# A change to a kernel

A Trainium2 kernel in Tile. Each change is traced through the code before it is run; then its result is given, and at the end why.

## The inputs

From the reference program:

~~~python
kernel_name = 'mk_cond_seq_d1_seqx_r2_4bd396'
~~~

The reference program's inputs, by name, type and shape:

~~~text
x: float32 [8, 1024, 512]
cond_1024: float32 [8, 512]
L0_cond_Wqkv: float32 [512, 1536]
L0_cond_Wproj: float32 [512, 512]
L0_cond_bproj: float32 [512]
L0_cond_W1: float32 [512, 2048]
L0_cond_b1: float32 [2048]
L0_cond_W2: float32 [2048, 512]
L0_cond_b2: float32 [512]
L0_cond_g1: float32 [512]
L0_cond_be1: float32 [512]
L0_cond_g2: float32 [512]
L0_cond_be2: float32 [512]
L0_cond_Wada: float32 [512, 3072]
L0_cond_bada: float32 [3072]
~~~

## The kernel

This version passes the check below. Parts that the changes do not touch are left out, as marked.

~~~python
from contextlib import ExitStack
import concourse.bass as bass
import concourse.tile as tile
from concourse import mybir
from concourse.bass import ts
from concourse.masks import make_causal_mask, make_identity
from concourse._compat import with_exitstack
F32 = mybir.dt.float32
BF16 = mybir.dt.bfloat16
AF = mybir.ActivationFunctionType
ALU = mybir.AluOpType
AX = mybir.AxisListType
PSUM = bass.MemoryType.PSUM
H = 16
EPS = 1e-5
MASKED = -1e30
@with_exitstack
def kernel_body(
    ctx: ExitStack,
    tc: tile.TileContext,
    x: bass.AP,
    cond: bass.AP,
# ... lines 23 to 36 left out
):
    nc = tc.nc
    B, T, D = x.shape
    HD = W1.shape[1]
    P = 128
    hd = D // H
    scale = float(hd) ** -0.5
    TB = 512
    NTT = TB // P
    NHALF = T // TB
    NC = D // P
    NF = HD // P
    HPG = P // hd
    NMOD = 6 * NC
    NQ = HD // D
    HB = D // 2
    RING = 8
    const = ctx.enter_context(tc.tile_pool(name="const", bufs=1))
    wp = ctx.enter_context(tc.tile_pool(name="wp", bufs=RING))
    kvp = ctx.enter_context(tc.tile_pool(name="kvp", bufs=3))
    act = ctx.enter_context(tc.tile_pool(name="act", bufs=2))
    xrp = ctx.enter_context(tc.tile_pool(name="xrp", bufs=2))
    pp = ctx.enter_context(tc.tile_pool(name="pp", bufs=1))
    rowp = ctx.enter_context(tc.tile_pool(name="rowp", bufs=1))
    tmp = ctx.enter_context(tc.tile_pool(name="tmp", bufs=2))
    small = ctx.enter_context(tc.tile_pool(name="small", bufs=2))
    kept = ctx.enter_context(tc.tile_pool(name="kept", bufs=1, space=bass.MemoryType.DRAM))
    ps_st = ctx.enter_context(tc.tile_pool(name="ps_st", bufs=1, space=PSUM))
    ps_po = ctx.enter_context(tc.tile_pool(name="ps_po", bufs=1, space=PSUM))
    ps_l = ctx.enter_context(tc.tile_pool(name="ps_l", bufs=1, space=PSUM))
    ctx.enter_context(tc.manual_schedule())
    blocks = [(b, h) for b in range(B) for h in range(NHALF)]
    NB = len(blocks)
# ... lines 70 to 73 left out
    NEVER = float("inf")
    SYNC, PIPE, SWITCH, TABLE = 100, 250, 150, 1283
    COLUMN = 0.84
    ISSUE, BEGIN, LAND = 425, 1000, 1200
    table = [None]
    spent = [0.0]
    def due(reads=(), writes=()):
        t = 0.0
        for k in reads:
            t = max(t, written.get(k, 0.0))
        for k in writes:
            t = max(t, left.get(k, 0.0))
        return t
    def note(engine, ns, reads=(), writes=(), port=False):
        start = max(now[engine], due(reads, writes))
        if port:
            start = max([start] + [b for a, b in pool_spans if a <= start < b])
        end = start + ns
        now[engine] = end
        if engine == "POOL":
            pool_spans.append((start, end))
            del pool_spans[:-16]
        for k in reads:
            left[k] = max(left.get(k, 0.0), end + SYNC)
        for k in writes:
            written[k] = end + SYNC
        return end
    def note_dma(ns, reads=(), writes=(), after=0.0):
        begun = max(now["SP"], due(reads, ()), after)
        now["SP"] = begun + ISSUE
        now["DMA"] = max(begun + BEGIN, now["DMA"]) + ns
        for k in writes:
            written[k] = now["DMA"] + LAND
    def note_pe(ns, form, reads=(), writes=()):
        now["PE"] = max(now["PE"], due(reads, writes))
        if shape[0] != form:
            shape[0] = form
            now["PE"] += SWITCH
        note("PE", ns, reads)
        spent[0] += ns
        for k in writes:
            written[k] = now["PE"] + PIPE
    def note_act(ns, func, reads=(), writes=()):
        if func is not None and table[0] != func:
            table[0] = func
            ns += TABLE
        note("ACT", ns, reads, writes)
    def sooner(reads, writes, dve, act):
        t = due(reads, writes)
        return "DVE" if max(now["DVE"], t) + dve <= max(now["ACT"], t) + act else "ACT"
    margin = [1500]
    def either(out, a, b, op, reads, writes):
        n = 1
        for d in out.shape[1:]:
            n *= d
        on_dve, on_pool = 60 + 1.24 * n, 120 + 2.28 * n
        t = due(reads, writes)
        if max(now["DVE"], t) + on_dve + margin[0] < max(now["POOL"], t) + on_pool:
            nc.vector.tensor_tensor(out, a, b, op)
            note("DVE", on_dve, reads, writes, port=True)
        else:
            nc.gpsimd.tensor_tensor(out, a, b, op)
            note("POOL", on_pool, reads, writes)
    banks = [ps_l.tile([P, TB], F32, tag=f"l{i}", name=f"bank_{i}") for i in range(3)]
    live = [False] * len(banks)
    BANK = "a bank"
    def bank_at():
        free = [left.get(("l", i), 0.0) for i in range(3) if not live[i]]
        return min(free, default=NEVER)
    def lin_bank():
        i = min(
            (i for i in range(3) if not live[i]),
            key=lambda i: left.get(("l", i), 0.0),
        )
        live[i] = True
        return i
    def copy_out(dst, bank, src, writes=(), last=True):
        key = ("l", bank)
        if sooner([key], writes, 690, 585) == "DVE":
            nc.vector.tensor_copy(dst, src)
            note("DVE", 690, [key], writes)
        else:
            nc.scalar.copy(dst, src)
            note_act(585, None, [key], writes)
        live[bank] = not last
    def combine_out(out, bank, src, other, reads=(), writes=(), op=ALU.add, last=True):
        ready = due([("l", bank)], writes)
        if op is ALU.add and out is not other and max(now["DVE"], ready) > max(now["ACT"], ready) + 3500:
            nc.scalar.copy(out, src)
            note_act(585, None, [("l", bank)], writes)
            either(out, out, other, op, [*reads, *writes], writes)
        else:
            nc.vector.tensor_tensor(out, src, other, op)
            note("DVE", 690, [("l", bank), *reads], writes)
        live[bank] = not last
    def matmul(ps, lhsT, rhs, start, stop, reads=(), bank=None):
        for j in range(HPG):
            r = slice(j * hd, (j + 1) * hd)
            columns = lhsT[:, r] if len(lhsT.shape) == 2 else lhsT[:, j, :]
            nc.tensor.matmul(
                ps[r, :], columns, rhs, start=start, stop=stop, skip_group_check=True
            )
        n = 1
        for d in rhs.shape[1:]:
            n *= d
        note_pe(2 * COLUMN * n, "columns", reads, [] if bank is None else [("l", bank)])
    MM = 853
    TR = 108
    def rows_of(w, i, k):
        r0 = (i * NC + k) * P
        return w[r0 : r0 + P, :]
    def quarter(w, i, kh, fh):
        r0, f0 = kh * HB, i * D + fh * HB
        if w is W2:
            r0, f0 = kh * (HD // 2) + i * HB, fh * HB
        return w[r0 : r0 + HB, f0 : f0 + HB].rearrange("(k p) n -> p k n", p=P)
    def mlp_steps(n):
        return [("u", n, i) for i in range(NQ)] + [("d", n, part) for part in range(4)]
# ... lines 192 to 233 left out
    def source_of(step):
        kind = step[0]
        if kind == "u":
            return W1, step[-1]
        return column_source[kind]
    ORDER = ("A11", "A12", "S2", "S1", "S3", "S4", "A22")
    DOWN_ORDER = (("A11", "S1"), ("S4", "A12"), ("S2",), ("S3", "A22"))
    AT = {"A11": (0, 0), "A12": (1, 0), "A22": (1, 1)}
    FULL = {"A11": (0, 0), "A12": (1, 0), "A21": (0, 1), "A22": (1, 1)}
    RAW = ((0, 0), (1, 0), (0, 1), (1, 1))
    GATES = {"a": (2, bproj), "m": (5, b2)}
    def raw_step(step):
        return step[0] in ("k", "q", "v") and step[1] == 0
# ... lines 247 to 274 left out
    def planned_time(w):
        parts = sum(8 * MM * len(DOWN_ORDER[step[2]]) for step in plan[w] if step[0] == "d")
        return parts + sum(costs.get(step[0], 0) for step in plan[w])
    ring, used, taken = [], set(), [0]
    freed = {}
    def fetch():
        while len(ring) < len(order) and (len(ring) < RING or len(ring) - RING in used):
# ... lines 282 to 286 left out
            w = wp.tile([P, D], F32, tag="w", name=f"w_{i}")
            note_dma(680, [], [("w", i)], freed.get(i - RING, 0.0) + 300)
            if len(at) == 4:
                nc.sync.dma_start(w.rearrange("p (k n) -> p k n", n=HB), quarter(*at))
            elif is_sum:
                nc.sync.dma_start(w, kept_sums[id(at[0]), at[1], at[2]])
            else:
                nc.sync.dma_start(w, rows_of(*at))
            ring.append(w)
    def take(count):
        i = taken[0]
        taken[0] += count
        return list(range(i, taken[0]))
    def piece(i):
        fetch()
        assert len(ring) > i
        return ring[i]
    def release(*indices):
        used.update(indices)
        for i in indices:
            freed.setdefault(i, now["PE"])
        fetch()
    def halves(i):
        return piece(i).rearrange("p (k n) -> p k n", n=HB)
    cond_sb = tmp.tile([P, TB], F32, tag="y", name="cond_sb")[:B, :]
    nc.sync.dma_start(cond_sb, cond)
    vecs = [(g1, NC), (be1, NC), (g2, NC), (be2, NC), (bproj, NC), (b2, NC), (b1, NF), (bada, NMOD)]
    n_rows = sum(n for _, n in vecs)
    rows = tmp.tile([P, TB], F32, tag="y", name="rows")[:n_rows, :P]
    at, r0 = [], 0
    for v, n in vecs:
        nc.scalar.dma_start(rows[r0 : r0 + n, :], v.rearrange("(c p) -> c p", p=P))
        at.append(r0)
        r0 += n
    O_G1, O_BE1, O_G2, O_BE2, O_BPROJ, O_B2, O_B1, O_BADA = at
    by_pe = {"a0", "a1", "m0", "m1", f"m{NB - 2}", f"m{NB - 1}"}
    Q = P // NTT
    def hat_tile(key):
        return tmp.tile([P, NTT, D], F32, tag="hat", name=f"hat_{key}", bufs=1)
    def load_x(n):
        b, h = blocks[n]
        rows = hat_tile(f"a{n}")
        written["hat free"] = NEVER
        for t in range(NTT):
            some = x[b, h * TB + t * P : h * TB + (t + 1) * P, :]
            if f"a{n}" in by_pe:
                nc.sync.dma_start(rows[:, t, :], some)
            else:
                nc.sync.dma_start(rows[ts(t, Q), :, :], some.rearrange("(t i) d -> i t d", i=Q))
            note_dma(3600, [], [("x", f"a{n}")])
        return rows
    x_pre = {0: load_x(0)}
    fetch()
    ident = const.tile([P, P], F32, tag="ident", name="ident")
    make_identity(nc, ident)
    mask = const.tile([P, P], F32, tag="mask", name="mask")
    make_causal_mask(nc, mask, MASKED)
    eps = const.tile([P, 1], F32, tag="eps", name="eps")
    nc.gpsimd.memset(eps, EPS)
    ones = const.tile([P, hd], F32, tag="ones", name="ones")
    nc.gpsimd.memset(ones, 1.0)
    minus_half = const.tile([P, NTT], F32, tag="minus_half", name="minus_half")
    nc.gpsimd.memset(minus_half, -0.5)
    minus_ones = const.tile([P, P], BF16, tag="minus_ones", name="minus_ones")
    nc.gpsimd.memset(minus_ones, -1.0)
    mcols = const.tile([P, NTT, P], BF16, tag="mcols", name="mcols")
    nc.gpsimd.memset(mcols, 0.0)
    ident_b = const.tile([P, P], BF16, tag="ident_b", name="ident_b")
    nc.vector.tensor_copy(ident_b, ident)
    cond_act = tmp.tile([P, TB], F32, tag="top", name="cond_act", bufs=1)[:B, :]
    nc.scalar.activation(cond_act, cond_sb, AF.Silu)
    warm = const.tile([P, 1], F32, tag="warm", name="warm")
    nc.scalar.activation(warm, eps, AF.Sqrt)
    table[0] = "sqrt"
    pc = banks[0][:, : NC * B].rearrange("p (c b) -> p c b", b=B)
    for c in range(NC):
        nc.tensor.transpose(pc[:, c, :], cond_act[:, ts(c, P)], ident[:B, :B])
    condT = const.tile([P, NC, B], F32, tag="condT", name="condT")
    nc.vector.tensor_copy(condT, pc)
    pcols = banks[1][:, :n_rows]
    nc.tensor.transpose(pcols, rows, ident[:n_rows, :n_rows])
    cols = const.tile([P, n_rows], F32, tag="cols", name="cols")
    nc.vector.tensor_copy(cols, pcols)
    modT = const.tile([P, NMOD, B], F32, tag="modT", name="modT")
    def modulation(i):
        at = take(4)
        fetch()
        if len(ring) <= at[-1]:
            yield [tail_key[0]], []
        part = {kf: halves(j) for kf, j in zip(RAW, at)}
        yield [("w", i) for i in at], [BANK]
        bank = lin_bank()
        pm = banks[bank][:, : NC * B].rearrange("p (c b) -> p c b", b=B)
        for c in range(NC):
            for k in range(NC):
                w = part[k // 2, c // 2][:, k % 2, ts(c % 2, P)]
                matmul(pm[:, c, :], w, condT[:, k, :], k == 0, k == NC - 1, [("w", i) for i in at], bank)
                note("PE", 90)
                yield [], []
        release(*at)
        combine_out(
            modT[:, ts(i, NC), :],
            bank,
            pm,
            cols[:, O_BADA + i * NC : O_BADA + (i + 1) * NC].unsqueeze(2).to_broadcast([P, NC, B]),
        )
    def half(i, size):
        return slice(i * size, (i + 1) * size)
    def spread(o):
        return cols[:, o : o + NC].unsqueeze(2).to_broadcast([P, NC, B])
    def norm_columns(name, shift_at, gain_at, o_g, o_b):
        gain = const.tile([P, NC, B], F32, tag=f"gain{name}", name=f"gain{name}")
        shift = const.tile([P, NC, B], F32, tag=f"shift{name}", name=f"shift{name}")
        one_plus = small.tile([P, NC, B], F32, tag="onep", name=f"onep{name}")
        nc.vector.tensor_scalar(one_plus, modT[:, ts(gain_at, NC), :], 1.0, None, ALU.add)
        nc.vector.tensor_tensor(gain, one_plus, spread(o_g), ALU.mult)
        nc.vector.tensor_tensor(shift, one_plus, spread(o_b), ALU.mult)
        nc.vector.tensor_tensor(shift, shift, modT[:, ts(shift_at, NC), :], ALU.add)
        return gain, shift
    columns_of = {}
    gate_rows = {}
    kept_rows = {}
    def gates(kind):
        i, bias = GATES[kind]
        at = take(4)
# ... lines 412 to 415 left out
        b_gate = tmp.tile([P, D], F32, tag="y", name=f"b_gate_{kind}")[:B, :]
        b_out = tmp.tile([P, D], F32, tag="y", name=f"b_out_{kind}")[:B, :]
        nc.sync.dma_start(b_gate, bada[i * D : (i + 1) * D].unsqueeze(0).to_broadcast([B, D]))
        nc.sync.dma_start(b_out, bias.unsqueeze(0).to_broadcast([B, D]))
        note_dma(200)
        note_dma(200)
        yield [("w", i) for i in at], [BANK]
        bank = lin_bank()
        ps = banks[bank][:B, :]
        for fh in range(2):
            for k in range(NC):
                if fh + k:
                    yield [], []
                nc.tensor.matmul(
                    ps[:, half(fh, HB)], condT[:, k, :], part[k // 2, fh][:, k % 2, :],
                    start=fh + k == 0, stop=k == NC - 1, skip_group_check=True,
# ... lines 432 to 437 left out
        for name, row in ((f"g{kind}", b_gate), (f"gb{kind}", b_out)):
            kept_rows[name] = kept.tile([B, D], F32, tag=f"kept_{name}", name=f"kept_{name}")
            nc.sync.dma_start(kept_rows[name], row)
            note_dma(200, [("gate", kind)])
    def gate_broadcasts(b, kind):
        name = f"g{kind}"
        row = rowp.tile([P, D], F32, tag=f"row{name}", name=f"row_{name}_{b}")
        nc.sync.dma_start(row, kept_rows[name][b : b + 1, :].to_broadcast([P, D]))
        gate_rows[name] = row
        note_dma(900, [], [("row", name)])
    def bias_row(n, kind):
        b = blocks[n][0]
        row = rowp.tile([P, D], F32, tag="rowgb", name=f"row_gb{kind}_{n}")
        nc.sync.dma_start(row, kept_rows[f"gb{kind}"][b : b + 1, :].to_broadcast([P, D]))
        gate_rows[f"gb{kind}"] = row
        note_dma(900, ["rowgb free"], [("row", f"gb{kind}", n)])
    jobs = []
    def add_job(job, reads, first=False):
        at = sum(1 for other in jobs if other[2]) if first else len(jobs)
        jobs.insert(at, (job, reads, first))
    def run_jobs(everything=False):
        while jobs and (
            everything or (now["DVE"] <= now["PE"] and due(jobs[0][1]) <= now["PE"])
        ):
            jobs.pop(0)[0]()
    act_jobs = []
    def run_act_jobs(everything=False):
        while act_jobs and (
            everything or (min(now["ACT"], now["DVE"]) <= now["PE"] + 1500 and due(act_jobs[0][1]) <= now["PE"])
        ):
            act_jobs.pop(0)[0]()
    pool_jobs = []
    def run_pool_jobs(everything=False):
        while pool_jobs and (
            everything or (now["POOL"] <= now["PE"] and due(pool_jobs[0][1]) <= now["PE"])
        ):
            pool_jobs.pop(0)[0]()
    excursions = []
    alone = [True]
    def excursion(job, reads, first=False):
        if alone[0]:
            job()
        else:
            excursions.insert(0 if first else len(excursions), (job, reads))
    def run_excursions(limit=None):
        n = len(excursions) if limit is None else min(limit, len(excursions))
        for _ in range(n):
            excursions.pop(0)[0]()
    def hurry():
        while jobs and due(jobs[0][1]) <= now["PE"] + 500:
            jobs.pop(0)[0]()
        while act_jobs and due(act_jobs[0][1]) <= now["PE"] + 500:
            act_jobs.pop(0)[0]()
        while excursions and due(excursions[0][1]) <= now["PE"] + 500:
            excursions.pop(0)[0]()
    hats = {}
    def normalize(tiles, key, sources):
# ... lines 495 to 497 left out
        mv = small.tile([P, NTT, 2], F32, tag="mv", name=f"mv_{key}")
        rstd = small.tile([P, NTT], F32, tag="rstd", name=f"rstd_{key}")
        offset = small.tile([P, NTT], F32, tag="offset", name=f"offset_{key}")
        def statistics(t):
            st = small.tile([P, nc.vector.BN_STATS_DIM], F32, tag="st", name=f"st_{key}_{t}")
# ... lines 503 to 515 left out
        def root():
            nc.scalar.activation(rstd, mv[:, :, 1], AF.Sqrt, bias=eps)
            note_act(300, "sqrt", [("mv", key)], [("rstd", key)])
            nc.vector.reciprocal(rstd, rstd)
            nc.vector.scalar_tensor_tensor(offset, mv[:, :, 0], -1.0, rstd, ALU.mult, ALU.mult)
            note("DVE", 360, [("rstd", key)], [("rstd", key)], port=True)
        def power():
            nc.gpsimd.tensor_scalar(rstd, mv[:, :, 1], EPS, None, ALU.add)
            nc.gpsimd.tensor_tensor(rstd, rstd, minus_half, ALU.pow)
            nc.gpsimd.tensor_scalar(offset, mv[:, :, 0], -1.0, None, ALU.mult)
            nc.gpsimd.tensor_tensor(offset, offset, rstd, ALU.mult)
            note("POOL", 1500, [("mv", key)], [("rstd", key)])
        to = [None]
        def apply_tile(t):
# ... lines 530 to 538 left out
            else:
                nc.scalar.activation(
                    xh, xt, AF.Identity, bias=offset[:, t : t + 1], scale=rstd[:, t : t + 1]
                )
                note_act(800, None, reads, writes)
        for t in range(NTT):
            add_job(lambda t=t: statistics(t), [sources[t]], key[0] == "m")
    def normalize_tile(xt, key, t, source):
        mv = small.tile([P, 2], F32, tag="mv1", name=f"mv_{key}_{t}")
        rstd = small.tile([P, 1], F32, tag="rstd1", name=f"rstd_{key}_{t}")
        offset = small.tile([P, 1], F32, tag="offset1", name=f"offset_{key}_{t}")
        st = small.tile([P, nc.vector.BN_STATS_DIM], F32, tag="st", name=f"st_{key}_{t}")
        nc.vector.bn_stats(st, xt)
        nc.vector.bn_aggr(mv, st)
        note("DVE", 850, [source], [("mv", key, t)])
        nc.scalar.activation(rstd, mv[:, 1:2], AF.Sqrt, bias=eps)
        note_act(300, "sqrt", [("mv", key, t)], [("rstd", key, t)])
        written["hat", key, t] = NEVER
        def apply():
            nc.vector.reciprocal(rstd, rstd)
            nc.vector.scalar_tensor_tensor(offset, mv[:, 0:1], -1.0, rstd, ALU.mult, ALU.mult)
            note("DVE", 360, [("rstd", key, t)], [("rstd", key, t)], port=True)
            if t == 0:
                hats[key] = hat_tile(key)
            nc.scalar.activation(hats[key][:, t, :], xt, AF.Identity, bias=offset, scale=rstd)
            note_act(800, None, [("rstd", key, t)], [("hat", key, t)])
        return apply
    def turn(key, rows, xm):
        small_blocks = xm.rearrange("p c n -> p (c n)")
        by_tile = small_blocks.rearrange("p (m h t i) -> p h m t i", m=NTT, h=NC, t=NTT)
        written["blocks", key] = NEVER
        def turn_tile(t):
            into = by_tile[:, :, :, t, :]
            nc.vector.transpose(into, rows[:, t, :].rearrange("p (h m i) -> p h m i", m=NTT, i=Q))
            done = [("blocks", key)] if t == NTT - 1 else []
            note("DVE", 620, [("hat", key, t)], done)
        for t in range(NTT):
            add_job(lambda t=t: turn_tile(t), [("hat", key, t)], key[0] == "m")
        yield [("blocks", key)], []
        held = kept.tile([P, NTT * D], F32, tag=f"held_{turns[0] % 2}", name=f"held_{key}")
        turns[0] += 1
        nc.sync.dma_start(held, small_blocks)
        note_dma(2600, [("blocks", key)], [("held", key)])
        yield [("held", key)], []
        for m in range(NTT):
            some = held[:, ts(m, D)].rearrange("(a i) d -> i a d", i=Q)
            nc.sync.dma_start(rows[ts(m, Q), :, :], some)
            note_dma(1250, [("held", key)], [("turned", key)])
        yield [("turned", key)], []
    HOLDING = 8000
    turns = [0]
    def modulated(key, gain, shift, b, guards):
        for t in ("B11", "B21", "B22", "T1", "T2", "T3", "T4"):
            written[key, t] = NEVER
        turned = key not in by_pe
        if turned:
            yield [*(("hat", key, t) for t in range(NTT)), *guards], []
        else:
            yield [("hat", key, 0), *guards], [BANK]
        got = hats.pop(key)
        xm = act.tile([P, NC, TB], F32, tag="xm", name=f"xm_{key}")
        sums = act.tile([P, 3, 2, HB], F32, tag="t", name=f"t_{key}")
        one, two = slice(0, 2), slice(2, 4)
        left_half, right_half = slice(0, HB), slice(HB, TB)
        part = {
            "B11": xm[:, one, left_half],
# ... lines 605 to 612 left out
        at = {t: (key, t) for t in part}
        if turned:
            yield from turn(key, got, xm)
        for c in range(NC):
            if turned:
                if c:
                    yield [("turned", key)], []
                source, out = ("turned", key), xm[:, c, :].rearrange("p (a x) -> p a x", x=P)
                values = got[:, :, ts(c, P)]
                if key[0] == "m":
                    out = xm[:, c, :].rearrange("p (t a x) -> p t a x", t=2, a=NTT)
                    values = values.rearrange("p a (t x) -> p t a x", t=2)
            else:
                if c:
                    yield [("hat", key, 0)], [BANK]
                bank = lin_bank()
                source, out, values = ("l", bank), xm[:, c, :], banks[bank]
                for t in range(NTT):
                    if t:
                        yield [("hat", key, t)], []
                    nc.tensor.transpose(banks[bank][:, ts(t, P)], got[:, t, ts(c, P)], ident)
                    note_pe(TR, "whole", [("hat", key, t)], [("l", bank)])
            writes = [at["B11"], at["T1"]] if c < 2 else [at["B21"], at["B22"]]
            if sooner([source], writes, 770, 780) == "DVE":
# ... lines 637 to 641 left out
            else:
# ... lines 643 to 645 left out
                )
                note_act(780, None, [source], writes)
            if not turned:
                live[bank] = False
            if c == NC - 1 and key[0] == "a":
                written["hat free"] = 0.0
# ... lines 652 to 656 left out
        for out, a, b in (("T3", "T2", "B11"), ("T4", "B21", "T2")):
            either(part[out], part[a], part[b], ALU.subtract, [at[a], at[b]], [at[out]])
    def accumulate(pairs, reads=(), close=True, uses=(), free=False):
        yield [*reads, *(("w", i) for i in uses[:1])], [BANK]
        bank = lin_bank()
        for i, (lhsT, rhs) in enumerate(pairs):
            if i:
                yield [], []
            landed = [("w", i) for i in uses[i : i + 1]]
            matmul(banks[bank], lhsT, rhs, i == 0, close and i == len(pairs) - 1, [*reads, *landed], bank)
            if free:
                freed[uses[i]] = now["PE"]
        return bank
# ... lines 670 to 672 left out
    SUMS = (("S1", "A21", "A22", ALU.add), ("S2", "S1", "A11", ALU.subtract),
            ("S3", "A11", "A21", ALU.subtract), ("S4", "A12", "S2", ALU.subtract))
    LABEL = {id(Wqkv): "qkv", id(W1): "up", id(W2): "down"}
    def keep(w, i, a, piece, reads):
        at = kept.tile([P, D], F32, tag=f"kept_{LABEL[id(w)]}_{i}_{a}", name=f"kept_{LABEL[id(w)]}_{i}_{a}")
        kept_sums[id(w), i, a] = at
        nc.sync.dma_start(at, piece)
        note_dma(680, reads)
    def weight_sums(step, part):
        w, i = source_of(step)
        stage = act.tile([P, NC, TB], F32, tag="hT", name=f"sums_{step[0]}_{i}", bufs=NQ)
        got = {"A11": part[0, 0], "A12": part[1, 0], "A21": part[0, 1], "A22": part[1, 1]}
        for j, (out, a, b, op) in enumerate(SUMS):
            got[out] = stage[:, j, :].rearrange("p (k n) -> p k n", n=HB)
            nc.gpsimd.tensor_tensor(got[out], got[a], got[b], op)
            keys = [("sums", *step, x) for x in (a, b)]
            note("POOL", 1290, keys, [("sums", *step, out)])
            keep(w, i, out, stage[:, j, :], [("sums", *step, out)])
        return got
    IN_PLACE = (("A22", "A21", "A22", ALU.add, "S1"), ("A21", "A11", "A21", ALU.subtract, "S3"),
                ("A11", "A22", "A11", ALU.subtract, "S2"), ("A12", "A12", "A11", ALU.subtract, "S4"))
    def preparation():
        todo = [(w, i) for w in (W1, W2) for i in range(NQ)]
        loaded = []
        def load(w, i):
            stage = act.tile([P, NC, TB], F32, tag="hT", name=f"prep_{LABEL[id(w)]}_{i}", bufs=NQ)
            got = {}
            for j, kf in enumerate(RAW):
                a = next(a for a in ("A11", "A12", "A21", "A22") if FULL[a] == kf)
                got[a] = stage[:, j, :]
                nc.sync.dma_start(got[a].rearrange("p (k n) -> p k n", n=HB), quarter(w, i, *kf))
                note_dma(680, [], [("prep", w is W2, i, a)])
            loaded.append((w, i, got, due([("prep", w is W2, i, a) for a in got])))
# ... lines 706 to 717 left out
    prepared = [None]
    def run_preparation(everything=False):
        while prepared[0] is not None:
            if not everything and (
                now["PE"] < prepared[0][1] or min(now["POOL"], now["DVE"]) > now["PE"]
            ):
                return
            try:
                prepared[0][1] = next(prepared[0][0])
            except StopIteration:
                prepared[0] = None
                written["prepared"] = 0.0
    summed = {}
    def sum_weights(step):
        at = take(4)
        part = {kf: halves(j) for kf, j in zip(RAW, at)}
        w = weight_sums(step, part)
        w.update({a: part[kf] for a, kf in AT.items()})
        summed[step] = at, w
    tail_key = [None]
    def strassen(step, x, dest, target, row, done):
# ... lines 739 to 747 left out
        def product(a, t, bank=None):
# ... lines 749 to 771 left out
        def blocks_of(bank):
            return banks[bank].rearrange("p (i n) -> p i n", n=HB)
        def partial(kind):
            return tmp.tile([P, 2, HB], F32, tag=kind, name=f"{kind}_{name}", bufs=1)
# ... lines 776 to 779 left out
        before = tail_key[0]
# ... lines 781 to 798 left out
        def tail():
            yield from product("S4", "B22", c)
            combine_out(dest(0, 1), c, blocks_of(c), u2, [k2], [target])
            yield from product("A22", "T4", d)
            combine_out(dest(1, 0), d, blocks_of(d), u2, [k2], [target])
            if raw:
                release(*at)
            written[key] = 0.0
            done()
# ... lines 808 to 810 left out
    def project_T(step, store, pool, tag, done):
        n = step[1]
        if tag == "kT" and n == 3:
            dst = act.tile([P, NC, TB], F32, tag="hT", name=f"{tag}_early_{n}", bufs=NQ)
            done = lambda: start(move_k(n))
        else:
            dst = pool.tile([P, NC, TB], F32, tag=tag, name=f"{tag}_{n}")
# ... lines 818 to 826 left out
    def project_v(step):
# ... lines 828 to 831 left out
        def valued_now():
            valued.add(n)
            written["v done", n] = 0.0
            if early:
                start(move_v(n))
        if early:
            v = act.tile([P, NTT, D], F32, tag="hT", name=f"v_early_{n}", bufs=NQ)
        else:
            v = kvp.tile([P, NTT, D], F32, tag="v", name=f"v_{n}", bufs=2)
# ... lines 841 to 849 left out
    def move_k(n):
        yield [("free for v", n - 1)], []
        k = kvp.tile([P, NC, TB], F32, tag="kT", name=f"kT_{n}")
        nc.sync.dma_start(k, kTs[n])
        written["kT moved", n] = now["PE"] + LANDING
        yield [("kT moved", n)], []
        kTs[n] = k
    def move_v(n):
        yield [("free for v", n)], []
        v = kvp.tile([P, NTT, D], F32, tag="v", name=f"v_{n}", bufs=2)
        nc.sync.dma_start(v, vs[n])
        written["v moved", n] = now["PE"] + LANDING
        yield [("v moved", n)], []
        vs[n] = v
    residual = {}
    y_count, y_keys = [0], {}
    def y_key(kind, new=False):
        if kind not in y_keys or new:
            y_keys[kind] = ("y", y_count[0] % 2)
            y_count[0] += 1
        return y_keys[kind]
    LANDING = 10000
    def add_to(xt, other, reads, writes, op=ALU.add):
        either(xt, xt, other, op, [*reads, *writes], writes)
    def project_out(n):
        at = take(NC)
        yield [("attended", n), ("xr begun", n)], []
        attT = qTs[n]
        tiles = [residual[n][:, t, :] for t in range(NTT)]
        last = n == NB - 1
        begun = []
        def begin(t):
            bank = yield from accumulate(
                [(attT[:, c, ts(t, P)], piece(at[c])) for c in range(NC - 1)], [("att", n)], False
            )
            begun.append(bank)
        for t, xt in enumerate(tiles):
# ... lines 887 to 902 left out
            y = tmp.tile([P, D], F32, tag="y", name=f"y_{n}_{t}", bufs=2)
# ... lines 904 to 919 left out
        def next_row():
            yield ["rowgb free"], []
            bias_row(n, "m")
# ... lines 923 to 926 left out
    def up(step):
        _, n, q = step
        def gelu():
            for i in range(NC):
                f = q * NC + i
                nc.scalar.activation(
                    hT[:, i, :], hT[:, i, :], AF.Gelu, bias=cols[:, O_B1 + f : O_B1 + f + 1]
                )
                k = q // 2 + 1
                note_act(590, "gelu", [("h", n, q)], [(n, f"B{k}1"), (n, f"B{k}2"), ("g", n, q)])
        def finished():
            if q == NQ - 1:
                written["m used", n] = 0.0
            excursion(gelu, [("h", n, q)], first=True)
# ... lines 941 to 945 left out
        hT = act.tile([P, NC, TB], F32, tag="hT", name=f"hT_{n}_{q}", bufs=NQ)
# ... lines 947 to 956 left out
    def settle(n, f, t, y, ky):
        c = half(f, HB)
        gate = gate_rows["gm"][:, c].unsqueeze(1).to_broadcast([P, 2, HB])
        keys = [("xr", n, 2 * t), ("xr", n, 2 * t + 1)]
        add_to(y, gate, [("row", "gm")], [ky], ALU.mult)
        add_to(residual[n][:, half(t, 2), c], y, [ky], keys)
    unstored = {}
    def some_rows(of, n, t):
        b, h = blocks[n]
        rows = of[b, h * TB + 2 * t * P : h * TB + (2 * t + 2) * P, :]
        return rows.rearrange("(t p) d -> p t d", p=P)
    def store(n, t):
        unstored.setdefault(n, 2)
        def when_added():
            yield [("xr", n, 2 * t), ("xr", n, 2 * t + 1)], []
            nc.sync.dma_start(some_rows(out, n, t), residual[n][:, half(t, 2), :])
            note_dma(1500, [("xr", n, 2 * t), ("xr", n, 2 * t + 1)])
            unstored[n] -= 1
            if unstored[n] == 0:
                written["stored", n] = now["PE"]
        start(when_added())
    def load_xr(n):
        if n > 1:
            yield [("stored", n - 2)], []
        xr = xrp.tile([P, NTT, D], F32, tag="xr", name=f"xr_{n}")
# ... lines 982 to 988 left out
        row = ("row", "gba", n)
        def add(t):
            add_to(xr[:, t, :], gate_rows["gba"], [row], [("xr", n, t)])
            if t == NTT - 1:
                written["rowgb free"] = due([("xr", n, i) for i in range(NTT)])
# ... lines 994 to 996 left out
    def down(n, part):
        left_half, right_half = slice(0, HB), slice(HB, TB)
        at = iter(take(NQ * len(DOWN_ORDER[part])))
# ... lines 1000 to 1003 left out
        def combine(engine, out, a, b):
            for q in range(2):
                views = [hTs[n, 2 * places[o][0] + q][:, :, places[o][1]] for o in (out, a, b)]
                if engine is nc.vector:
                    engine.tensor_tensor(*views, ALU.subtract)
                    note("DVE", 1250, [(n, a), (n, b)], [(n, out)], port=True)
                else:
                    either(*views, ALU.subtract, [(n, a), (n, b)], [(n, out)])
# ... lines 1012 to 1036 left out
        def last_product(u3, next_pieces):
# ... lines 1038 to 1046 left out
            for m in range(2):
# ... lines 1048 to 1059 left out
                y = tmp.tile([P, HB], F32, tag="y", name=f"y_last_{m}")
# ... lines 1061 to 1067 left out
        def stage(kind, tag, bufs=1):
            return tmp.tile([P, 2, HB], F32, tag=tag, name=f"{kind}_d_{n}", bufs=bufs)
        def key(kind):
            return {"u1": "p1", "u3": "p1", "u5": "u4", "u2": "u2"}.get(kind) or y_key(kind)
# ... lines 1072 to 1172 left out
    def linear(windows):
        for w in windows:
            for step in plan[w]:
                yield from perform(step)
    main, sides = [None, None], []
    stream = {"due": 0.0, "rate": 0.0}
    def advance(thread):
        try:
            thread[1] = next(thread[0])
        except StopIteration:
            thread[0] = None
            if thread is not main:
                sides.remove(thread)
    def start(it):
        thread = [it, None]
        sides.append(thread)
        advance(thread)
    def wait_of(need):
        reads, writes = need
        t = due(reads, [k for k in writes if k is not BANK])
        if BANK in writes:
            t = max(t, bank_at())
        return max(0.0, t - now["PE"])
    def threads():
        return sides + ([main] if main[0] is not None else [])
    def linear_wait():
        return min((wait_of(thread[1]) for thread in threads()), default=NEVER)
# ... lines 1200 to 1208 left out
        before = spent[0]
# ... lines 1210 to 1215 left out
    def drain():
        while threads():
            work()
    done_linear = [0.0]
    def open_main(windows, rate):
        main[0] = linear(windows)
        stream["due"] = done_linear[0] = 0.0
        stream["rate"] = rate
        advance(main)
    def until(condition):
        while not condition():
            work()
    def step_aside(reads, writes):
        while threads():
            if linear_wait() == NEVER:
                hurry()
            own, other = wait_of((reads, writes)), linear_wait()
            if done_linear[0] < stream["due"]:
                if other > own + 100:
                    break
            elif own <= max(other, 50):
                break
            work()
        while BANK in writes and bank_at() == NEVER:
            work()
        run_jobs()
        run_act_jobs()
        run_pool_jobs()
        run_preparation()
    TRIANGLE = [[0], [1, 3], [2]]
# ... lines 1246 to 1284 left out
    def keys_of(n, kh):
        return kTs[n - blocks[n][1] + kh]
    def diagonals(parts, sc):
        if parts[-1][4] == parts[0][4]:
            first, span = parts[0][3] - P, len(parts) * P
            return span, sc[:, :, first : first + span].rearrange("p j (a c) -> p j a c", c=P)
        return 2 * P, sc.rearrange("p j (a c) -> p j a c", c=2 * P)[:, :, :, P:]
    def scores(n, g, parts):
        h = blocks[n][1]
        for gg in {part[4]: None for part in parts}:
            if (n, gg) not in maxima:
                maxima[n, gg] = small.tile([P, 2, NTT, HPG], F32, tag="mx", name=f"mx_{n}_{gg}")
        reads = [("qT", n), ("kT", n - h + parts[0][1])]
        if (
            linear_wait() > 3000
            and not any(live)
            and wait_of((reads, ["st"])) > wait_of((reads, [BANK])) + 1000
        ):
            scores_by_heads(n, g, parts, reads)
# ... lines 1304 to 1307 left out
    def scores_by_heads(n, g, parts, reads):
        h = blocks[n][1]
        for some in (range(HPG - 1), range(HPG - 1, HPG)):
            step_aside(reads, [BANK])
            of = {j: lin_bank() for j in some}
            for qt, kh, c0, w, gg in parts:
                for j, bank in of.items():
                    r = slice(j * hd, (j + 1) * hd)
                    nc.tensor.matmul(
                        banks[bank][:, c0 : c0 + w],
                        qTs[n][r, gg, ts(qt, P)],
                        keys_of(n, kh)[r, gg, :w],
                        start=True,
                        stop=True,
                        skip_group_check=True,
                    )
                note_pe(2 * COLUMN * w, "rows", reads, [("l", bank) for bank in of.values()])
            for j, bank in of.items():
                if parts[0][1] == h:
                    span, place = diagonals(parts, banks[bank].unsqueeze(1))
                    place = place[:, 0]
                    shape_of = mask.unsqueeze(1).to_broadcast(place.shape)
                    nc.vector.tensor_tensor(place, place, shape_of, ALU.add)
                    note("DVE", 120 + 1.04 * span, [("l", bank)])
                for qt, kh, c0, w, gg in parts:
                    nc.vector.tensor_reduce(
                        maxima[n, gg][:, kh, qt, j : j + 1], banks[bank][:, c0 : c0 + w], axis=AX.X, op=ALU.max
                    )
                    note("DVE", 170 + w, [("l", bank)], [("mx", n, gg)])
                live[bank] = False
    def scores_at_once(n, g, parts, reads):
        h = blocks[n][1]
        step_aside(reads, ["st"])
        sc = ps_st.tile([P, HPG, TB], F32, tag="st", name=f"sc_{n}_{g}_{parts[0][0]}_{parts[0][1]}")
        for qt, kh, c0, w, gg in parts:
            for j in range(HPG):
                r = slice(j * hd, (j + 1) * hd)
                nc.tensor.matmul(
                    sc[:, j, c0 : c0 + w],
                    qTs[n][r, gg, ts(qt, P)],
                    keys_of(n, kh)[r, gg, :w],
                    start=True,
                    stop=True,
                    skip_group_check=True,
                )
            note_pe(2 * COLUMN * w, "rows", reads, ["st"])
        if parts[0][1] == h:
            span, place = diagonals(parts, sc)
            shape_of = mask.unsqueeze(1).unsqueeze(1)
            nc.vector.tensor_tensor(place, place, shape_of.to_broadcast(place.shape), ALU.add)
            note("DVE", 165 + 4.16 * span, ["st"])
        for qt, kh, c0, w, gg in parts:
            nc.vector.tensor_reduce(
                maxima[n, gg][:, kh, qt, :], sc[:, :, c0 : c0 + w], axis=AX.X, op=ALU.max
            )
            note("DVE", 170 + 4.14 * w, ["st"], [("mx", n, gg)])
    def split_maxima(n, g, h):
        mx = maxima.pop((n, g))
        m = mx[:, 0, :, :]
        split = mcols.rearrange("p t (j c) -> p t j c", c=hd)
        high, middle, low = (split[:, :, :, i] for i in range(3))
        rest = small.tile([P, NTT, HPG], F32, tag="rest", name=f"rest_{n}_{g}")
        if h:
            nc.vector.tensor_tensor(m, m, mx[:, 1, :, :], ALU.max)
            note("DVE", 180, [("mx", n, g)], [("mx", n, g)], port=True)
        ready = due([("mx", n, g)])
        on_pool = max(now["POOL"], ready) + 1000 < max(now["DVE"], ready) + 2200
        engine = nc.gpsimd if on_pool else nc.vector
        engine.tensor_copy(high, m)
        engine.tensor_tensor(rest, m, high, ALU.subtract)
        engine.tensor_copy(middle, rest)
        engine.tensor_tensor(low, rest, middle, ALU.subtract)
        for _ in range(4):
            if on_pool:
                note("POOL", 250, [("mx", n, g)], [("rows", n, g)])
            else:
                note("DVE", 180, [("mx", n, g)], [("rows", n, g)], port=True)
        rows_due.append((n, g))
    def maxima_rows():
        while rows_due:
            n, g = rows_due.pop(0)
            step_aside([("rows", n, g)], [BANK])
            bank = lin_bank()
            for qt in range(NTT):
                for j in range(HPG):
                    r = slice(j * hd, (j + 1) * hd)
                    nc.tensor.matmul(
                        banks[bank][r, ts(qt, P)], mcols[:, qt, r], ident_b,
                        start=True, stop=True, skip_group_check=True,
                    )
            note_pe(TB * COLUMN / 2, "columns", [("rows", n, g)], [("l", bank)])
            row = tmp.tile([P, TB], BF16, tag="mrow", name=f"mrow_{n}_{g}")
            nc.scalar.copy(row, banks[bank])
            note_act(585, None, [("l", bank)], [("mrow", n, g)])
            live[bank] = False
            m_rows[n, g] = row
    free_p = list(range(3))
    first_end, unadded = (0, NC - 1), []
    outs, totals = {}, {}
    def weights_T(n, g, parts):
        h = blocks[n][1]
        qT = qTs[n]
        reads = [("qT", n), ("kT", n)] + [("mrow", n, gg) for gg in {part[3] for part in parts}]
        step_aside(reads, ["st"])
        st = ps_st.tile([P, HPG, TB], F32, tag="st", name=f"st_{n}_{g}_{parts[0][0]}")
        for k, c0, w, gg in parts:
            row = m_rows[n, gg]
            for j in range(HPG):
                r = slice(j * hd, (j + 1) * hd)
                nc.tensor.matmul(
                    st[:, j, c0 : c0 + w],
                    minus_ones[r, :],
                    row[r, TB - w :],
                    start=(c0 == 0),
                    stop=False,
                    skip_group_check=True,
                )
        for k, c0, w, gg in parts:
            kT = keys_of(n, k // NTT)
            for j in range(HPG):
                r = slice(j * hd, (j + 1) * hd)
                nc.tensor.matmul(
                    st[:, j, c0 : c0 + w],
                    kT[r, gg, ts(k % NTT, P)],
                    qT[r, gg, TB - w :],
                    start=False,
                    stop=True,
                    skip_group_check=True,
                )
            note_pe(2.5 * COLUMN * w, "rows", reads, ["st"])
        slot = free_p.pop(0)
        pT = pp.tile([P, HPG, TB], F32, tag=f"p{slot}", name=f"pT_{n}_{g}_{parts[0][0]}")
        used = parts[-1][1] + parts[-1][2]
        nc.scalar.activation(pT[:, :, :used], st[:, :, :used], AF.Exp, scale=scale)
        note_act(170 + 3.34 * used, "exp", ["st"], [("p", slot)])
        if parts[0][0] >= h * NTT:
            for _, c0, _, _ in parts:
                diagonal = pT[:, :, c0 : c0 + P]
                nc.gpsimd.affine_select(
                    diagonal,
                    diagonal,
                    pattern=[[0, HPG], [1, P]],
                    compare_op=ALU.is_ge,
                    fill=0.0,
# ... lines 1452 to 1456 left out
    def weigh(n, g, parts, pT, slot, last):
        h = blocks[n][1]
        reads = [("p", slot), ("v", n - h + parts[-1][0] // NTT)]
        step_aside(reads, ["po"] if parts[0][0] == 0 else [])
        if parts[0][0] == 0:
            outs[n, g] = ps_po.tile([P, TB], F32, tag="o", name=f"po_{n}_{g}")
        po = outs[n, g]
        for k, c0, w, _ in parts:
            v = vs[n - h + k // NTT]
            for j in range(HPG):
                r = slice(j * hd, (j + 1) * hd)
                nc.tensor.matmul(
                    po[r, TB - w :],
                    v[:, k % NTT, g * P + j * hd : g * P + (j + 1) * hd],
                    pT[:, j, c0 : c0 + w],
                    start=(k == 0),
                    stop=last,
                    skip_group_check=True,
                )
            note_pe(2 * COLUMN * w, "columns", reads, ["po"])
    def finish(n, g):
        run_jobs(True)
        acc, slot = totals.pop((n, g))
        more = unadded if (n, g) == first_end else []
        step_aside([("acc", n, g), *(("p", slot) for *_, slot in more)], [BANK])
        bank = lin_bank()
        terms = [(0, TB, acc, slot)] + [(c0, w, pT, slot) for parts, pT, slot in more for _, c0, w, _ in parts]
        for i, (c0, w, term, held) in enumerate(terms):
            for j in range(HPG):
                r = slice(j * hd, (j + 1) * hd)
                nc.tensor.matmul(
                    banks[bank][r, TB - w :], ones, term[:, j, c0 : c0 + w],
                    start=i == 0, stop=i == len(terms) - 1, skip_group_check=True,
                )
            note_pe(2 * COLUMN * w, "columns", [("acc", n, g), ("p", held)], [("l", bank)])
        free_p.extend([slot, *(held for *_, held in more)])
        top = tmp.tile([P, TB], F32, tag="top", name=f"top_{n}_{g}", bufs=1)
        rec = tmp.tile([P, TB], F32, tag="rec", name=f"rec_{n}_{g}", bufs=1)
        kr = "rec"
        nc.scalar.copy(rec, banks[bank])
        note_act(585, None, [("l", bank)], [kr])
        live[bank] = False
        nc.scalar.copy(top, outs.pop((n, g)))
        note_act(585, None, ["po"], ["top"])
        part = TB // 4
        def invert(i):
            some = rec[:, i * part : (i + 1) * part]
            nc.vector.reciprocal(some, some)
            note("DVE", 920, [kr], [kr])
# ... lines 1506 to 1519 left out
        def quotient():
            invert(3)
            if n == NB - 1 and g == NC - 2:
                nc.vector.tensor_tensor(qTs[n][:, g, :], top, rec, ALU.mult)
                note("DVE", 700, [kr, "top"], [("att", n)], port=True)
            else:
                nc.gpsimd.tensor_tensor(qTs[n][:, g, :], top, rec, ALU.mult)
                note("POOL", 1285, [kr, "top"], [("att", n)])
            if g == NC - 1:
                written["attended", n] = 0.0
# ... lines 1530 to 1538 left out
        for _, c0, w, _ in parts:
# ... lines 1540 to 1618 left out
    def next_scores():
        until(lambda: units[unit_at[0]][0] in projected)
        scores(*units[unit_at[0]])
        unit_at[0] += 1
    def pace(ns):
        stream["due"] += ns * stream["rate"]
    def exp_need(parts):
        used = parts[-1][1] + parts[-1][2]
        return 600 + 900 * used / TB
    def score_need(n, g, parts):
        ns = 300 + sum(100 + 2100 * w / TB for _, _, _, w, _ in parts)
        return ns + (150 + 550 * len(parts) if parts[0][1] == blocks[n][1] else 0)
# ... lines 1631 to 1649 left out
    for _ in range(len(TRIANGLE)):
# ... lines 1651 to 1665 left out
_INS = [
# ... lines 1667 to 1682 left out
_OUTS = [((8, 1024, 512), "float32")]
def kernel(**inputs):
# ... lines 1685 to 1691 left out
    for name in _INS:
        a = _np.ascontiguousarray(inputs[name])
        arrays[f"in_{name}_dram"] = a
        args.append(
            nc.dram_tensor(
# ... lines 1697 to 1699 left out
    for i, (shape, dtype) in enumerate(_OUTS):
        dt = _mybir.dt.from_np(_np.dtype(dtype))
        args.append(nc.dram_tensor(f"out_{i}_dram", shape, dt, kind="ExternalOutput").ap())
# ... lines 1703 to 1708 left out
~~~

## The check

Each version is built for the chip and then run in the instruction-level simulator with its race detector on. The run must end, and the outputs must be finite and agree with the reference within bounds. A version can fail by a data race, a semaphore race, a deadlock, NaN or inf, wrong values, a read of memory that it has not written, or a refusal by the build. The simulator fills memory that was never written with NaN and refuses most reads of bytes that still belong to an earlier tile. Tile gives a tile its slot at its first write; tiles of one tag take their slots in the order in which the code first writes them, while other ready work may be reordered; a deadlock over slots is found when the kernel is built.

## Change 1, to the kernel above

~~~diff
--- before.py
+++ after.py
@@ -351,8 +351,6 @@
     nc.gpsimd.memset(minus_ones, -1.0)
     mcols = const.tile([P, NTT, P], BF16, tag="mcols", name="mcols")
     nc.gpsimd.memset(mcols, 0.0)
-    ident_b = const.tile([P, P], BF16, tag="ident_b", name="ident_b")
-    nc.vector.tensor_copy(ident_b, ident)
     cond_act = tmp.tile([P, TB], F32, tag="top", name="cond_act", bufs=1)[:B, :]
     nc.scalar.activation(cond_act, cond_sb, AF.Silu)
     warm = const.tile([P, 1], F32, tag="warm", name="warm")
@@ -1386,20 +1384,11 @@
     def maxima_rows():
         while rows_due:
             n, g = rows_due.pop(0)
-            step_aside([("rows", n, g)], [BANK])
-            bank = lin_bank()
-            for qt in range(NTT):
-                for j in range(HPG):
-                    r = slice(j * hd, (j + 1) * hd)
-                    nc.tensor.matmul(
-                        banks[bank][r, ts(qt, P)], mcols[:, qt, r], ident_b,
-                        start=True, stop=True, skip_group_check=True,
-                    )
-            note_pe(TB * COLUMN / 2, "columns", [("rows", n, g)], [("l", bank)])
-            row = tmp.tile([P, TB], BF16, tag="mrow", name=f"mrow_{n}_{g}")
-            nc.scalar.copy(row, banks[bank])
-            note_act(585, None, [("l", bank)], [("mrow", n, g)])
-            live[bank] = False
+            row = tmp.tile([P, NTT, HPG, hd], BF16, tag="mrow", name=f"mrow_{n}_{g}")
+            nc.vector.transpose(
+                row.rearrange("p t j i -> p (t j i)"), mcols.rearrange("p t c -> p (t c)")
+            )
+            note("DVE", 620, [("rows", n, g)], [("mrow", n, g)])
             m_rows[n, g] = row
     free_p = list(range(3))
     first_end, unadded = (0, NC - 1), []
@@ -1412,16 +1401,20 @@
         st = ps_st.tile([P, HPG, TB], F32, tag="st", name=f"st_{n}_{g}_{parts[0][0]}")
         for k, c0, w, gg in parts:
             row = m_rows[n, gg]
-            for j in range(HPG):
-                r = slice(j * hd, (j + 1) * hd)
-                nc.tensor.matmul(
-                    st[:, j, c0 : c0 + w],
-                    minus_ones[r, :],
-                    row[r, TB - w :],
-                    start=(c0 == 0),
-                    stop=False,
-                    skip_group_check=True,
-                )
+            some = row[:, NTT - w // P :, :, :]
+            into = st[:, :, c0 : c0 + w].rearrange("p j (t a i) -> p j t a i", a=NTT, i=hd)
+            for step in range(HPG):
+                for bank in range(HPG):
+                    a = (bank + step) % NTT
+                    r = slice(a * hd, (a + 1) * hd)
+                    nc.tensor.matmul(
+                        into[:, bank, :, a, :],
+                        minus_ones[r, :],
+                        some[r, :, bank, :],
+                        start=(c0 == 0 and step == 0),
+                        stop=False,
+                        skip_group_check=True,
+                    )
         for k, c0, w, gg in parts:
             kT = keys_of(n, k // NTT)
             for j in range(HPG):
~~~

### Trace

1. The diff, hunk by hunk.
 - Hunk 1 drops `ident_b` (const pool, BF16 [128,128]) and the Vector copy that filled it.
 - Hunk 2, in `maxima_rows`, drops the `step_aside`, the `lin_bank`, sixteen matmuls and the ScalarE copy. `row` becomes [128,4,4,32] BF16 under the same tag `mrow`, and one `nc.vector.transpose` from `mcols` fills it.
 - Hunk 3, in `weights_T`, replaces four matmuls per part with sixteen. They go into strided columns of `st` (tag `st`), take K from quadrant `a`, and have a new start condition.

2. Does anything still read `ident_b`? The only printed reader was the removed matmul `mcols[:, qt, r], ident_b`. Other functions are partly left out and cannot be checked. In the printed lines the name closes cleanly.

3. What does the transpose put in `row`? The constants are D=512, H=16, hd=32, HPG=4, NTT=4 and TB=512.
 - `split = mcols.rearrange("p t (j c) -> p t j c", c=hd)` places the high, middle and low pieces at c=0, 1, 2. `nc.gpsimd.memset(mcols, 0.0)` supplied the other 29 columns.
 - The Trainium skill states that the Vector transpose works on independent 32×32 blocks, SBUF to SBUF.
 - Block b = 4t+j therefore gives row[32a+i, t, j, x] = mcols[32a+x, t, 32j+i].
 - Quadrant a holds query 32a+x of tile t for head j, with its pieces on partitions i. Every byte of the 1024 per partition is written, and both operands are BF16.

 The operand is legal, and no NaN can come from it.

4. Do the new matmuls pick the matching values?
 - `into` splits a column as t·128 + a·32 + i.
 - First trip, w=512, step=0, bank=0: a=0, output `into[:, 0, :, 0, :]` is [128,4,32], and the moving operand `some[0:32, :, 0, :]` is [32,4,32].
 - Middle trip, step=2, bank=3: a=5%4=1. Head 3, queries 32..63 of each tile, partitions 32..63.
 - Last trip, step=3, bank=3: a=6%4=2, partitions 64..95.
 - For w=128 the slice starts at t=3, which agrees with the old `TB - w`.
 - `minus_ones[r, :]` starts on the same quadrant as the moving operand. The sum over i is minus the three pieces, as before.

 The values match the old ones exactly, since the old copy of these BF16 pieces was lossless.

5. Are the start flags right? `st` is [128,4,512] F32, so each head is exactly one 2 KiB bank.
 - At c0=0, step 0 visits banks 0..3 once each with start. With M=128 this clears the bits over all four quadrants of the bank.
 - Steps 1..3 write other columns without start. Their bits are clear, so they overwrite and set them.
 - Parts with c0>0 behave likewise. The `kT` matmuls then add with `start=False`.

 Taken in program order, no partial sum is lost and no stale bank content is added.

6. Is `mcols` safe against the next `split_maxima`, with the bank wait gone?
 - The transpose is an access Tile records, so the next write of `high`, `middle` or `low` waits for it. The transpose in turn waits for the Pool or Vector writes.
 - The removed `step_aside`, `lin_bank` and `live[bank] = False` leave together, so no bank stays marked live.
 - `m_rows[n, g] = row` is set before `weights_T` reads it in either version.
 - The planner key `("mrow", n, g)` is still written by `note`.

7. Could the `mrow` slots lock up? The pool `tmp` has bufs=2, and the size stays 1024 bytes per partition. The first writer moves from ScalarE to Vector at the same place in the code. The order of `mrow` writes against their readers is as in the old text, and the caller is left out. No printed line forms a cycle.

8. Which row tile writes which bank?
 - Before the change, the maximum term and the score term for head j both used `r = slice(j * hd, (j + 1) * hd)`. Bank j was written only from row tile j, and the K=32 matmuls of `scores_at_once` and `scores_by_heads` hold to the same pairing.
 - Now the order on TensorE is (bank, row tile): step 0: (0,0) (1,1) (2,2) (3,3). Step 1: (0,1) (1,2) (2,3) (3,0). Step 2: (0,2) (1,3) (2,0) (3,1). Step 3: (0,3) (1,0) (2,1) (3,2).
 - So bank 0 is written from row tiles 0, 1, 2 and 3, and then from row tile 0 again by the `kT` matmul.
 - Every write has M=128, so all four quadrants of the bank are shared.

9. Does anything order (0,0) before (0,1)?
 - The Trainium skill's PSUM page says different row tiles may not access one bank at the same time, that software must synchronise them, and that overlap raises the collision error or gives silently wrong sums.
 - Both writes belong to one tile on one engine. Tile gives two TensorE instructions queue order only, which is not enough across row tiles; it asks for a separate PSUM tile per row tile. Here one tile `st` serves all of them, and no semaphore falls between the steps.

10. Does the rotation `a = (bank + step) % NTT` close this?
 - Within one step, the four matmuls sit on distinct row tiles and distinct banks, so those four do not meet.
 - Across steps, (0,1) is held behind (1,1) because both use row tile 1. The pair (1,1) and (0,0) are on different row tiles and run side by side. With equal lengths, (0,0) starts first, so it should have stopped streaming by then.
 - The skill's tensor-engine page also reports that matmuls were seen to start and end in program order. That makes an actual overlap unlikely, but the same page shows neighbouring tiles starting about 4 ns apart, and the PSUM page still asks for explicit synchronisation across row tiles.
 - The rotation spaces the accesses by timing; it adds no dependency between (0,0) and (0,1). The same holds between step 3's (0,3) and the first `kT` matmul on bank 0, row tile 0.

 This suspicion stays open: no printed line orders these writes.

11. Space: `ident_b` frees 256 bytes per partition and nothing grows. Vector reads `mcols` and writes `row` in SBUF, both from partition 0 with one tensor input, so the two-input quadrant rule does not arise.

12. Weighing. The arithmetic, the indices, the start bits and the tile lifetimes all close. One fault remains: `into[:, bank, :, a, :]` sends four row tiles into one PSUM bank with nothing but queue order between them, from the first `weights_T` on and on every schedule. The forecast is a PSUM bank conflict reported as a race. The main doubt is whether the rotation, together with in-order matmul completion, is accepted as an order.

Verdict before the run: it fails with a data race (chance of passing: 37 in 100).

### Result

The version failed with a data race.

~~~text
PsumBankConflict: PSUM bank conflict (core 0): PE WRITE(st_0_0_0_949) and the earlier PE WRITE(st_0_0_0_949) both use PSUM bank 0, partitions 0-31, and nothing orders them: the earlier instruction is PE instruction #555 and engine PE is only synchronized with PE instructions through #509. PSUM collision: two Tensor Engine matmuls from different row tiles (stationary operands at SBUF partitions 0 and 32, tiling mode 32x128) write the same PSUM bank quadrant (partitions 0-127 and 0-127) without ordering. The PE array runs different row tiles of one tiling mode concurrently; on trn2 this is NRT error 1004 (PSUM_COLLISION) at 4 or more fp32 columns per matmul and silently wrong sums at 1-2 columns.
Prior Instruction I-950 :  PE Matmult wait:S[DVE_49]>=62 out=[dt.float32@st_0_0_0_949_set:[[2048, 128], [128, 4], [1, 32]]] in=[dt.bfloat16@mrow_0_0_815_set:[[512, 32], [128, 4], [1, 32]], dt.bfloat16@minus_ones_146_set:[[128, 32], [1, 128]]] start_tensor_calc=True stop_tensor_calc=False tile_size=(32, 128) tile_position=(0, 0) ldweights=False 
Current Instruction I-954 :  PE Matmult out=[dt.float32@st_0_0_0_949_set+32:[[2048, 128], [128, 4], [1, 32]]] in=[dt.bfloat16@mrow_0_0_815_set+16384:[[512, 32], [128, 4], [1, 32]], dt.bfloat16@minus_ones_146_set+4096:[[128, 32], [1, 128]]] start_tensor_calc=False stop_tensor_calc=False tile_size=(32, 128) tile_position=(32, 0) ldweights=False 
~~~

## Trying a fix

Steps 8 and 9 of the trace found this. The earlier write, #555 (I-950), uses row tile 0, and I-954, at +32 of the same `st`, uses row tile 32. Both hit PSUM bank 0, partitions 0-127, in mode 32x128; PE is synchronised only through #509. The repair must contract head j in quadrant j.

~~~diff
--- before.py
+++ after.py
@@ -1385,9 +1385,11 @@
         while rows_due:
             n, g = rows_due.pop(0)
-            row = tmp.tile([P, NTT, HPG, hd], BF16, tag="mrow", name=f"mrow_{n}_{g}")
-            nc.vector.transpose(
-                row.rearrange("p t j i -> p (t j i)"), mcols.rearrange("p t c -> p (t c)")
-            )
-            note("DVE", 620, [("rows", n, g)], [("mrow", n, g)])
+            row = tmp.tile([P, TB], BF16, tag="mrow", name=f"mrow_{n}_{g}")
+            into = row.rearrange("p (t a x) -> p t a x", a=NTT, x=hd)
+            pieces = mcols.rearrange("p t (j c) -> p t j c", c=hd)
+            for j in range(HPG):
+                for a in range(NTT):
+                    nc.vector.transpose(into[ts(j, hd), :, a, :], pieces[ts(a, hd), :, j, :])
+            note("DVE", HPG * NTT * 190, [("rows", n, g)], [("mrow", n, g)])
             m_rows[n, g] = row
     free_p = list(range(3))
@@ -1402,18 +1404,14 @@
         for k, c0, w, gg in parts:
             row = m_rows[n, gg]
-            some = row[:, NTT - w // P :, :, :]
-            into = st[:, :, c0 : c0 + w].rearrange("p j (t a i) -> p j t a i", a=NTT, i=hd)
-            for step in range(HPG):
-                for bank in range(HPG):
-                    a = (bank + step) % NTT
-                    r = slice(a * hd, (a + 1) * hd)
-                    nc.tensor.matmul(
-                        into[:, bank, :, a, :],
-                        minus_ones[r, :],
-                        some[r, :, bank, :],
-                        start=(c0 == 0 and step == 0),
-                        stop=False,
-                        skip_group_check=True,
-                    )
+            for j in range(HPG):
+                r = slice(j * hd, (j + 1) * hd)
+                nc.tensor.matmul(
+                    st[:, j, c0 : c0 + w],
+                    minus_ones[r, :],
+                    row[r, TB - w :],
+                    start=(c0 == 0),
+                    stop=False,
+                    skip_group_check=True,
+                )
         for k, c0, w, gg in parts:
             kT = keys_of(n, k // NTT)
~~~

Each transpose moves block (a, j) to quadrant j, columns t*128 + a*32 + x, so `row` has head j on its own row tile and queries in order. Bank j is then written only from row tile j, by both terms. Space is unchanged and the Vector transposes have one input each. The new risk is sixteen transposes per row whose input and output start in different quadrants, which the build might refuse; the changed estimate may also move the planned order. Passing is more likely. Chance of passing: 77 in 100.

The patched version passed the check.

The patched version passed, though it was not run on a chip. The patch cures the fault: bank j of `st` is again written from row tile j alone, by both terms. The run also shows that the build accepts a `nc.vector.transpose` whose input and output start in different quadrants. Only twelve of the sixteen transposes per row do so; the four with `a == j` stay in one quadrant. Contracting head j in quadrant j is one repair, not the only one: ordering the writes of different row tiles, or giving each row tile its own PSUM bank, would also meet the rule. The patch gives up the change's new `weights_T` loop, and it replaces the single transpose with sixteen per row. The bank and `ident_b` stay gone.

## Why change 1 failed

The rule that decides the case is that different row tiles may not access one PSUM bank at the same time and that software must synchronize them. It comes from the Trainium skill's PSUM page. Before the change, `r = slice(j * hd, (j + 1) * hd)` in both terms kept bank j to row tile j.

Chip harm is unclear. A real overlap at 128 columns would raise the collision error, but the skill's TensorE page reports matmuls starting and ending in program order, and the rotation puts a matmul of row tile 1 between this pair. Whether they overlap is not run.

The trace in hindsight. The forecast was right. Steps 8 and 9 decided it.

Step 8 has one false phrase: `scores_by_heads` does not "hold to the same pairing". It uses `of = {j: lin_bank() for j in some}` over three banks, so head 3 takes one of those; what holds is one row tile per bank while it is live.

The result settles step 10's doubt for the checker: rotation and in-order completion count as no order. Its later pair, (0,3) against the first `kT` matmul, is likely the same fault, not run; the patched version lacks it. Step 10's timing is a guess.

To carry over. When a change reslices row-tiled matmuls, such as these with K=32, list (bank, row tile) for every write: if two row tiles of one tiling mode share a bank and quadrant, queue order and rotation do not order them for the checker, even at disjoint columns.
